# A change to a kernel

A Trainium2 kernel in raw Bass. Each change is traced through the code before it is run; then its result is given, and at the end why.

## The inputs

From the reference program:

~~~python
kernel_name = 'mk_prb_d2_jaxref_r8_a70e6d'
~~~

The reference program's inputs, by name, type and shape:

~~~text
L0_attn_x: float32 [16, 512, 128]
L0_attn_norm_w: float32 [128]
L0_attn_Wq: float32 [128, 128]
L0_attn_Wk: float32 [128, 64]
L0_attn_Wv: float32 [128, 64]
L0_attn_Wo: float32 [128, 128]
L0_attn_gate: float32 []
L0_attn_log_temperature: float32 []
L0_ffn_Wr: float32 [128, 16]
L0_ffn_br: float32 [16]
L0_ffn_W1: float32 [16, 128, 256]
L0_ffn_b1: float32 [16, 256]
L0_ffn_W2: float32 [16, 256, 128]
L0_ffn_b2: float32 [16, 128]
L1_attn_w_q: float32 [128, 128]
L1_attn_w_k: float32 [128, 32]
L1_attn_w_v: float32 [128, 32]
L1_attn_w_o: float32 [128, 128]
L1_attn_g: float32 [128]
L1_ffn_router_w: float32 [8, 128]
L1_ffn_gate_w: float32 [8, 352, 128]
L1_ffn_up_w: float32 [8, 352, 128]
L1_ffn_down_w: float32 [8, 128, 352]
~~~

## The kernel

This version passes the check below. Parts that the changes do not touch are left out, as marked.

~~~python
from contextlib import ExitStack
import numpy as np
import concourse.bass as bass
from concourse import mybir
F32 = mybir.dt.float32
BF16 = mybir.dt.bfloat16
U32 = mybir.dt.uint32
ALU = mybir.AluOpType
ACT = mybir.ActivationFunctionType
AX = mybir.AxisListType.X
P = 128
D = 128
NB, L = 16, 512
T = NB * L
NT = L // P
# ... lines 16 to 22 left out
E1, F1 = 8, 352
FC1 = 3
QKV1 = D + 2 * KV1 * DH1
PRJ1 = QKV1 + E1
GRP = 2 * P
# ... lines 28 to 33 stand in the diff
    def at(self, b):
        self.base, self.n = b * self.per, 0
    def link(self, ins):
        self.n += 1
        ins.then_inc(self.sem, 1)
        self.eng.wait_ge(self.sem, self.base + self.n)
    def link_apart(self, ins):
        self.n += 1
        ins.then_inc(self.sem, 1)
        self.eng.wait_ge(self.sem, self.base + self.n)
        passed(self.eng, self.passed)
    def end(self):
        assert self.n == self.per, (self.sem, self.n, self.per)
def passed(eng, count):
    eng.sem_inc(count, 1)
def allocators(nc, ctx):
    taken = []
    def clear():
        with nc.Block() as block:
            @block.gpsimd
            def _(pool):
                for num in sorted(taken):
                    if num - 1 not in taken:
                        end = next(n for n in range(num, 999) if n not in taken)
                        pool.sem_clear(range(num, end))
    ctx.callback(lambda: clear() if taken else None)
    def sb(name, shape, dt=F32):
        return ctx.enter_context(nc.sbuf_tensor(name, shape, dt))
    def ps(name, shape, dt=F32):
        return ctx.enter_context(nc.psum_tensor(name, shape, dt))
    def sem(name):
        s = ctx.enter_context(nc.semaphore(name))
        taken.append(s.num)
        return s
    return sb, ps, sem
def setup(nc, k, i):
    with ExitStack() as ctx:
        sb, ps, sem = allocators(nc, ctx)
# ... lines 72 to 78 left out
        with nc.Block() as block:
            @block.sync
            def _(sp):
                sp.dma_start(w0[:], i["w0cat"]).then_inc(loaded, 16)
                sp.dma_start(w1[:], i["w1cat"]).then_inc(loaded, 16)
                sp.dma_start(k.wo0[:], i["L0_attn_Wo"]).then_inc(loaded, 16)
                sp.dma_start(k.wo1[:], i["L1_attn_w_o"]).then_inc(loaded, 16)
                sp.dma_start(g0[:], i["norms"]).then_inc(loaded, 16)
                sp.dma_start(k.gate[:], i["gate"]).then_inc(loaded, 16)
                sp.dma_start(k.temp[:], i["logt"]).then_inc(loaded, 16)
                sp.dma_start(k.br0[:], i["br0"]).then_inc(loaded, 16)
                sp.wait_ge(loaded, 8 * 16)
            @block.gpsimd
            def _(pool):
                nc.gpsimd.memset(k.ident_b[:], 0.0)
                nc.gpsimd.memset(k.causal[:], 0.0)
# ... lines 95 to 100 stand in the diff
                                        base=0, pattern=[[-1, P]], channel_multiplier=1).then_inc(pool_made, 1)
                nc.gpsimd.affine_select(out=k.ident_b[:], in_=k.ident_b[:], compare_op=ALU.not_equal, fill=1.0,
                                        base=0, pattern=[[-1, P]], channel_multiplier=1)
                nc.gpsimd.affine_select(out=k.causal[:], in_=k.causal[:], compare_op=ALU.is_ge, fill=-1e30,
                                        base=0, pattern=[[1, P]], channel_multiplier=-1)
                nc.gpsimd.affine_select(out=k.tri[:], in_=k.tri[:], compare_op=ALU.is_gt, fill=0.0,
                                        base=0, pattern=[[1, P]], channel_multiplier=-1).then_inc(pool_made, 1)
                nc.gpsimd.memset(k.ones_b[:], 1.0)
                nc.gpsimd.memset(k.ones_f[:], 1.0)
                nc.gpsimd.memset(k.zeros[:], 0.0).then_inc(pool_made, 1)
            @block.scalar
            def _(act):
                act.wait_ge(loaded, 8 * 16)
                nc.scalar.activation(k.temp[:, 1:2], k.temp[:, 0:1], ACT.Exp).then_inc(act_made, 1)
            @block.vector
            def _(dve):
                dve.wait_ge(loaded, 8 * 16)
                nc.vector.tensor_scalar(k.w0[:, 0:QKV0], w0[:, 0:QKV0], g0[:, 0:1], None, ALU.mult)
                nc.vector.tensor_scalar(k.w1[:, 0:QKV1], w1[:, 0:QKV1], g0[:, 1:2], None, ALU.mult)
# ... lines 120 to 125 stand in the diff
                nc.vector.tensor_scalar(k.run1[:], k.iota[:, 0:E1], float(REG), None, ALU.mult)
                dve.wait_ge(act_made, 1)
                nc.vector.tensor_scalar(k.temp[:, 2:3], k.temp[:, 1:2], -1.0, 80.0, ALU.mult, ALU.add).then_inc(dve_made, 1)
                dve.wait_ge(dve_made, 2)
                nc.vector.tensor_scalar(k.temp[:, 3:4], k.temp[:, 2:3], 0.0, None, ALU.min)
def batch(i, o):
    return 2 * i + o, i + o // 2, o % 2
# ... lines 133 to 143 left out
def layer0_attention(nc, k, x_d, base_d, meta_d, xs_d):
    with ExitStack() as ctx:
        sb, ps, sem = allocators(nc, ctx)
        x = sb("a_x", [P, 2, NT, D])
        xn = sb("a_xn", [P, 2, NT, D])
        xs = sb("a_xs", [P, 2, NT, D])
# ... lines 150 to 169 left out
        bs = sb("a_bs", [P, 2, NT, D])
# ... lines 171 to 182 left out
        meta = sb("a_meta", [P, 2, 4 * NT], U32)
# ... lines 184 to 196 left out
        scattered = k.scattered0
        meta_out = [sem(f"a_meta_out{p}") for p in range(2)]
# ... lines 199 to 201 left out
        dve_ln, dve_qkv, dve_main, pool_ln, pool_fac = (sem(f"a_{n}") for n in ("dve_ln", "dve_qkv", "dve_main", "pool_ln", "pool_fac"))
        with nc.Block() as block:
            @block.vector
            def _(dve):
                nc.vector.memset(kz[:], 0.0).then_inc(x_used, 2)
                nc.vector.memset(ss[:], 0.0)
                nc.vector.memset(mv[:], 0.0).then_inc(exp_done, 2)
                nc.vector.memset(stats[:], 0.0).then_inc(pv_tile, 2 * NT)
                nc.vector.memset(rs[:], 0.0).then_inc(wo_used, 2)
        with nc.Block() as block:
            @block.sync
            def _(sp):
                def load(i, o):
                    b, h, p = batch(i, o)
                    sp.wait_ge(x_used, b + 1)
                    passed(sp, k.passed_sp)
                    sp.dma_start(x[:, p], x_d[bass.ds(b * L, L), :].rearrange("(t p) d -> p t d", p=P)).then_inc(x_in[p], 16)
# ... lines 219 to 223 left out
                def store_base(i, o):
                    b, h, p = batch(i, o)
                    sp.wait_ge(wo_used, b + 3)
                    passed(sp, k.passed_sp)
                    sp.dma_start(base_d[bass.ds(b * L, L), :].rearrange("(t p) d -> p t d", p=P), bs[:, p]).then_inc(base_out[p], 16)
                def body(i, o):
                    prev, nxt, nxt2, nxt3 = flags(i, o)
# ... lines 231 to 245 left out
            def _(dve):
# ... lines 247 to 392 left out
            def _(pool):
# ... lines 394 to 436 left out
                def body(i, o):
                    prev, nxt, nxt2, nxt3 = flags(i, o)
# ... lines 439 to 453 left out
            def _(act):
# ... lines 455 to 490 left out
                def body(i, o):
                    prev, nxt, nxt2, nxt3 = flags(i, o)
# ... lines 493 to 521 left out
            def _(pe):
# ... lines 523 to 592 left out
                def body(i, o):
                    prev, nxt, nxt2, nxt3 = flags(i, o)
# ... lines 595 to 632 left out
                output(0, NB - 1)
PRO_DVE_A = 11
# ... lines 635 to 642 stand in the diff
        self.causal = sb("causal", [P, P], BF16)
        self.tri = sb("tri", [P, P], BF16)
# ... lines 645 to 650 stand in the diff
        self.w0 = sb("w0", [P, PRJ0])
# ... lines 652 to 657 left out
        self.run0 = sb("run0", [P, E0])
# ... lines 659 to 665 stand in the diff
        sb, ps, sem = allocators(nc, ctx)
        chain, fill_ready, zero_out = sem(name + "_chain"), sem(name + "_fill"), sem(name + "_zero")
        fill = sb(name + "_fill", [P, n_exp], U32)
        cnt = sb(name + "_cnt", [P, n_exp])
# ... lines 670 to 673 left out
        before = sb(name + "_before", [P, n_exp])
# ... lines 675 to 679 left out
        live = sb(name + "_live", [P, n_grp])
        with nc.Block() as block:
            def zero_tails(eng, experts):
                eng.wait_ge(fill_ready, 1)
# ... lines 684 to 696 stand in the diff
                c = Chain(dve, chain, 0)
                c.at(0)
                nc.vector.tensor_copy(fill[:], run[:]).then_inc(fill_ready, 1)
# ... lines 700 to 715 left out
                c.link(nc.vector.tensor_reduce(experts[:], begun[:], AX, ALU.add))
                c.link(nc.vector.tensor_reduce(moved[:, 0], move[:], AX, ALU.add))
                nc.vector.tensor_scalar(k.table[:, 0:n_grp, 1], experts[:], float(P), -float(P), ALU.mult, ALU.add)
# ... lines 719 to 731 stand in the diff
        x = sb(name + "_x", [P, NBUF, GT, D])
        w = sb(name + "_w", [P, NBUF, wcols])
        xT = sb(name + "_xT", [P, 2, GRP])
        g = sb(name + "_g", [P, 2, GRP])
        h = sb(name + "_h", [P, 2, chunks, GRP])
        y = sb(name + "_y", [P, NBUF, GT, D])
# ... lines 738 to 751 stand in the diff
            def _(sp):
                def load(j, i, q):
                    row = sp.value_load(k.table[0:1, bass.ds(j, 1), 0], min_val=0, max_val=rows)
# ... lines 755 to 782 stand in the diff
                    j = NBUF * i + q
                    if not (final and q >= NBUF - 2):
                        rows_of(j + 2, i + (q + 2) // NBUF, (q + 2) % NBUF)
                    if not (final and q >= NBUF - 1):
                        up(j + 1, i + (q + 1) // NBUF, (q + 1) % NBUF)
                    down(j, i, q)
                rows_of(0, 0, 0)
                rows_of(1, 0, 1)
                up(0, 0, 0)
                for q in range(NBUF):
                    turn(0, q)
                with eng.Fori(1, last) as i:
                    for q in range(NBUF):
# ... lines 796 to 801 stand in the diff
                    pe.wait_ge(x_in[q], 16 * (i + 1))
                    if not isinstance(j, int) or j >= 2:
                        pe.wait_ge(xT_sb, j - 1)
                    for t in range(GT):
                        last = nc.tensor.transpose(ps_x[q % 2][:, t * P:(t + 1) * P], x[:, q, t, :], k.ident[:])
                    last.then_inc(xT_ps, 1)
                def up(j, i, q):
# ... lines 809 to 818 left out
                def down(j, i, q):
                    pe.wait_ge(h_sb, chunks * (j + 1))
                    if not isinstance(j, int) or j >= 2:
                        pe.wait_ge(y_sb, j - 1)
# ... lines 823 to 827 left out
                    last.then_inc(y_ps, 1)
# ... lines 829 to 836 stand in the diff
                    for c in range(chunks):
# ... lines 838 to 847 left out
                def load_weights(j, q):
                    row = act.value_load(k.table[0:1, bass.ds(j, 1), 1], min_val=0, max_val=(n_exp - 1) * P)
# ... lines 850 to 856 stand in the diff
                    static = isinstance(i, int)
                    if static and i == 0 and q == 0:
                        return
# ... lines 860 to 869 stand in the diff
                    dve.wait_ge(xT_ps, j + 1)
                    if not isinstance(j, int) or j >= 2:
                        dve.wait_ge(h_ps, chunks * (j - 1))
                    nc.vector.tensor_copy(xT[:, q % 2, :], ps_x[q % 2][:, 0:GRP]).then_inc(xT_sb, 1)
                def up(j, i, q):
                    if not gated:
                        return
                    if not isinstance(j, int) or j >= 2:
                        dve.wait_ge(y_ps, j - 1)
                    for c in range(chunks):
                        u = (q * chunks + c) % 4
                        dve.wait_ge(g_sb, chunks * j + c + 1)
# ... lines 882 to 891 stand in the diff
                        nc.vector.tensor_tensor(y[:, q], src, b2, ALU.add).then_inc(y_sb, 1)
                pipeline(dve, rows_of, up, down)
TERMS = 9
SROW = TERMS * DH1
# ... lines 896 to 902 stand in the diff
        xb = sb("c_xb", [P, 2, NT, D])
        mt = sb("c_mt", [P, 2, 4 * NT], U32)
        gy = sb("c_gy", [P, 2, 2 * NT, D])
# ... lines 906 to 916 left out
        rf = sb("c_rf", [P, NT, DH1])
# ... lines 918 to 936 left out
        rcp = sb("c_rcp", [P, NT, HL])
# ... lines 938 to 944 stand in the diff
        oh = sb("c_oh", [P, NT, E1])
        ohb = sb("c_ohb", [P, NT, E1], BF16)
        pos = sb("c_pos", [P, NT, E1])
        ohp = sb("c_ohp", [P, NT, E1])
        slotf = sb("c_slotf", [P, NT])
        sl = sb("c_sl", [P, 2, NT], U32)
        ps_mx = [ps(f"c_ps_mx{n}", [P, L]) for n in range(2)]
        ps_e = ps("c_ps_e", [P, 2, 2, L])
        ps_v = ps("c_ps_v", [P, L])
# ... lines 954 to 963 stand in the diff
            "kT_ps", "kT_sb", "kr_r", "km_r", "kl_r", "kb_r", "qT_ps", "qT_sb", "qr_r", "qm_r", "ql_r")
        (mx_ps, mx_done, mt_ps, sh_ready, s_ps, exp_done, pv, ov_sb, ot_ps, ot_sb, sT_ps, sT_sb, wo_ps, wo_sb,
# ... lines 966 to 973 stand in the diff
                def load(i, o):
                    b, h, p = batch(i, o)
                    if not (isinstance(b, int) and b < 2):
                        sp.wait_ge(comb_done, b - 1)
                        passed(sp, k.passed_sp)
                    sp.dma_start(xb[:, p], base_d[bass.ds(b * L, L), :].rearrange("(t p) d -> p t d", p=P)).then_inc(base_in[p], 16)
                    sp.dma_start(mt[:, p], meta_d[bass.ds(b * P, P), :]).then_inc(meta_in[p], 16)
                def k_stack(i, o):
# ... lines 982 to 991 left out
                    for dst in (kmx, kex):
                        for a in range(3):
                            sp.dma_start(dst[3 * DH1 * a:3 * DH1 * (a + 1), p], kb[:]).then_inc(k_in[p], 16)
                def q_stack(i, o):
# ... lines 996 to 998 left out
                    for t in range(TERMS):
                        sp.dma_start(qst[DH1 * t:DH1 * (t + 1), p], qp[:, t // 3, :]).then_inc(q_in[p], 16)
                def shift(i, o, g):
                    b, h, p = batch(i, o)
                    sp.wait_ge(sh_ready, 4 * b + g + 1)
                    passed(sp, k.passed_sp)
# ... lines 1005 to 1020 stand in the diff
                    if nxt:
                        k_stack(i, o + 1)
# ... lines 1023 to 1033 stand in the diff
                load(0, 0)
                load(0, 1)
                sp.dma_start(rf[:], rf_d.rearrange("(t p) d -> p t d", p=P)).then_inc(const_in, 16)
                sp.wait_ge(made, 3)
                sp.dma_start(kex[SROW:SROW + 2], ones2[:]).then_inc(const_in, 16)
# ... lines 1039 to 1051 stand in the diff
                    b, h, p = batch(i, o)
                    pool.wait_ge(meta_in[p], 16 * (h + 1))
                    if not (isinstance(b, int) and b < 2):
                        pool.wait_ge(comb_done, b - 1)
                    passed(pool, k.passed_pool)
                    for n in range(2 * NT):
                        nc.gpsimd.indirect_dma_start(
                            gy[:, p, n, :], None, ys_d,
                            bass.IndirectOffsetOnAxis(ap=mt[:, p, n:n + 1], axis=0)).then_inc(gathered[p], 16)
                def combine(ln, i, o):
                    b, h, p = batch(i, o)
                    ln.at(b)
                    pool.wait_ge(gathered[p], 16 * 2 * NT * (h + 1))
                    pool.wait_ge(base_in[p], 16 * (h + 1))
# ... lines 1066 to 1070 left out
                    nc.gpsimd.tensor_tensor(x1[:, p], gsum[:], xb[:, p], ALU.add).then_inc(comb_done, 1)
                def norms(ln, i, o):
# ... lines 1073 to 1084 left out
                    nc.gpsimd.tensor_tensor(tmp4[:, 1], r2[:, p], r2[:, p], ALU.mult).then_inc(rstd_ready, 1)
# ... lines 1086 to 1099 left out
                def v_rows(i, o):
                    b, h, p = batch(i, o)
                    pool.wait_ge(prj_sb, NT * (b + 1))
                    pool.wait_ge(pv, 16 * (b - 1) + 2 if not (isinstance(b, int) and b < 1) else 2)
# ... lines 1104 to 1106 left out
                def parts(i, o):
# ... lines 1108 to 1110 left out
                    nc.gpsimd.tensor_tensor(kr[:], k32[:], kh[:], ALU.subtract).then_inc(kr_ready, 1)
                    pool.wait_ge(qT_sb, b + 1)
                    pool.wait_ge(qm_ready, b)
                    nc.gpsimd.tensor_tensor(qr[:], q32[:], qp[:, 0, :], ALU.subtract).then_inc(qr_ready, 1)
                    pool.wait_ge(km_ready, b + 1)
                    pool.wait_ge(kb_ready, b)
                    nc.gpsimd.tensor_tensor(kl[:], kr[:], km[:], ALU.subtract).then_inc(kl_ready, 1)
                    pool.wait_ge(qm_ready, b + 1)
                    nc.gpsimd.tensor_tensor(qp[:, 2, :], qr[:], qp[:, 1, :], ALU.subtract).then_inc(ql_ready, 1)
                def residual(i, o):
# ... lines 1121 to 1123 left out
                    pool.wait_ge(wo_sb, b)
                    nc.gpsimd.tensor_tensor(sx[:], sall[:], xr[:, p], ALU.add).then_inc(sx_ready, 1)
                def scatter(i, o):
                    b, h, p = batch(i, o)
                    pool.wait_ge(slot_ready, b + 1)
                    passed(pool, k.passed_pool)
                    for t in range(NT):
# ... lines 1131 to 1136 stand in the diff
                    if nxt:
                        parts(i, o + 1)
                        v_rows(i, o + 1)
                    if prev:
# ... lines 1141 to 1146 stand in the diff
                    if nxt3:
                        gather(i, o + 3)
                    if nxt2:
                        rotate(i, o + 2)
                gather(0, 0)
                nc.gpsimd.memset(kex[:], 0.0).then_inc(made, 1)
                nc.gpsimd.memset(qk[:], 0.0).then_inc(pv, 2)
                nc.gpsimd.memset(vp[:], 0.0).then_inc(vp_made, 1)
                combine(ln, 0, 0)
                norms(ln, 0, 0)
                pool.wait_ge(vp_made, 1)
                nc.gpsimd.memset(vp[:, :, :, :, DH1:DH1 + 1], 1.0).then_inc(vp_made, 1)
                pool.wait_ge(const_in, 32)
                pool.wait_ge(vp_made, 2)
# ... lines 1161 to 1166 left out
                scatter(0, 0)
                gather(0, 2)
# ... lines 1169 to 1176 stand in the diff
                    b, h, p = batch(i, o)
                    gs = 16 * b + s
# ... lines 1179 to 1188 left out
                def xT_copy(i, o):
# ... lines 1190 to 1192 left out
                    nc.scalar.activation(xnT[:], ps_j[:], ACT.Copy).then_inc(xT_sb, 1)
# ... lines 1194 to 1210 left out
                def qT_copy(i, o):
                    b, h, p = batch(i, o)
                    _, hq, pq = batch(i, o + 1)
# ... lines 1214 to 1224 left out
                def body(i, o):
                    prev, nxt, nxt2, nxt3 = flags(i, o)
# ... lines 1227 to 1255 left out
            def _(dve):
# ... lines 1257 to 1263 left out
                def shifts(i, o, g):
                    b, h, p = batch(i, o)
                    dve.wait_ge(mt_ps, 4 * b + g + 1)
                    if not (isinstance(b, int) and 4 * b + g < 2):
                        dve.wait_ge(sh_in[g % 2], 32 * (2 * b + g // 2))
                    src = ps_j[0:NT * HL, 0:P]
                    nc.vector.tensor_scalar(shb[:, g % 2, 0, :], src, -1.0, None, ALU.mult).then_inc(dve_sh, 1)
                    dve.wait_ge(dve_sh, 4 * b + g + 1)
                    nc.vector.scalar_tensor_tensor(shb[:, g % 2, 1, :], src, -1.0, shb[:, g % 2, 0, :],
                                                   ALU.mult, ALU.subtract).then_inc(sh_ready, 1)
                def normalise(i, o, g):
                    b, h, p = batch(i, o)
                    dve.wait_ge(ot_ps, 4 * b + g + 1)
                    src = ps_j[:].rearrange("p (t h c) -> p t h c", t=NT, h=HL)
# ... lines 1278 to 1280 left out
                    nc.vector.reciprocal(rcp[:], src[:, :, :, DH1]).then_inc(dve_ot, 1)
                    dve.wait_ge(dve_ot, 4 * b + g + 1)
                    nc.vector.tensor_tensor(sall[:, :, 32 * g:32 * (g + 1)].rearrange("p t (h d) -> p t h d", h=HL),
                                            src[:, :, :, 0:DH1], rcp[:].unsqueeze(3).to_broadcast([P, NT, HL, DH1]),
                                            ALU.mult).then_inc(ot_sb, 1)
                def output(i, o):
# ... lines 1287 to 1295 stand in the diff
                        dve.wait_ge(sx_ready, b - 1)
                    dve.wait_ge(comb_done, b + 1)
# ... lines 1298 to 1303 left out
                def k_join(i, o):
                    b, h, p = batch(i, o)
                    _, hq, pq = batch(i, o + 1)
                    if not (isinstance(b, int) and b < 1):
                        dve.wait_ge(k_in[pq], 16 * 6 * hq)
# ... lines 1309 to 1337 left out
                def slots(i, o):
# ... lines 1339 to 1346 left out
                    dve.wait_ge(rank_used, b + 1)
# ... lines 1348 to 1354 stand in the diff
                def statistics(i, o):
                    b, h, p = batch(i, o)
                    ln.at(b)
# ... lines 1358 to 1366 left out
                def normal_rows(i, o):
                    b, h, p = batch(i, o)
                    dve.wait_ge(rstd_ready, b + 1)
                    dve.wait_ge(scattered[p], 16 * NT * h)
# ... lines 1371 to 1380 left out
                def body(i, o):
                    prev, nxt, nxt2, nxt3 = flags(i, o)
# ... lines 1383 to 1435 left out
            def _(pe):
# ... lines 1437 to 1542 left out
                def body(i, o):
                    prev, nxt, nxt2, nxt3 = flags(i, o)
# ... lines 1545 to 1601 left out
                values(0, NB - 1, 15)
# ... lines 1603 to 1661 stand in the diff
    base = dram("base", [T, D])
# ... lines 1663 to 1682 stand in the diff
    ang = (np.arange(L, dtype=np.float32)[:, None] * theta[None, :]).astype(np.float32)
    sign = np.where(np.arange(L) % 2 == 1, -1.0, 1.0).astype(np.float32)
    return (np.cos(ang) + sign[:, None] * np.sin(ang)).astype(np.float32)
def laid_out(a):
# ... lines 1687 to 1692 left out
    down = np.zeros((E1, FC1 * P, D), a["L1_ffn_down_w"].dtype)
# ... lines 1694 to 1715 left out
def kernel(**inputs):
    import concourse.bacc as bacc
    from concourse.bass_utils import run_bass_kernel_spmd
# ... lines 1719 to 1725 stand in the diff
~~~

## The check

Each version is built for the chip and then run in the instruction-level simulator with its race detector on. The run must end, and the outputs must be finite and agree with the reference within bounds. A version can fail by a data race, a semaphore race, a deadlock, NaN or inf, wrong values, a read of memory that it has not written, or a refusal by the build. The simulator fills memory that was never written with NaN and refuses most reads of bytes that still belong to an earlier tile. The race detector takes semaphore waits and drains, with what follows from them, as order. Queue order serves between TensorE's matmuls and transposes, except in the row-tile case below; on another engine it does not order a compute instruction's write after an earlier compute instruction's read, whatever the distance. It also counts as data races, when nothing orders them, two engines on one PSUM bank and 32-partition quadrant, reads included; two matmuls from different row tiles of one tiling mode into one bank and quadrant; and two Pool instructions in which different Q7 cores both read or both write the same 16 partitions, the cores being counted from each operand's start partition. A wait on an engine's compute instruction covers its earlier compute instructions. Most reads of SBUF or PSUM bytes last written under another tensor's name are refused, padding included.

## Change 1, to the kernel above

~~~diff
--- before.py
+++ after.py
@@ -28,6 +28,7 @@
 REG = T + GRP
 NG0 = 2 * T // GRP + E0
 NG1 = T // GRP + E1
+NBUF = 8
 class Chain:
     def __init__(self, eng, sem, per, passed_count=None):
         self.eng, self.sem, self.per, self.passed = eng, sem, per, passed_count
@@ -95,6 +96,9 @@
                 nc.gpsimd.memset(k.ident[:], 0.0).then_inc(pool_made, 1)
                 nc.gpsimd.memset(k.tri[:], 1.0).then_inc(pool_made, 1)
                 nc.gpsimd.memset(k.mhalf[:], -0.5)
+                nc.gpsimd.memset(k.pads[:], 0.0)
+                nc.gpsimd.iota(k.pad_ids[:], pattern=[[1, GRP // P]], base=T, channel_multiplier=GRP // P)
+                nc.gpsimd.iota(k.token_i[:], pattern=[[P, NT]], base=0, channel_multiplier=1)
                 nc.gpsimd.iota(k.iota_i[:], pattern=[[1, 128]], base=0, channel_multiplier=0).then_inc(pool_made, 1)
                 pool.wait_ge(pool_made, 3)
                 nc.gpsimd.affine_select(out=k.ident[:], in_=k.ident[:], compare_op=ALU.not_equal, fill=1.0,
@@ -120,6 +124,8 @@
                 nc.vector.tensor_copy(k.w0[:, QKV0:PRJ0], w0[:, QKV0:PRJ0])
                 nc.vector.tensor_copy(k.w1[:, QKV1:PRJ1], w1[:, QKV1:PRJ1])
                 dve.wait_ge(pool_made, 3)
+                nc.vector.tensor_copy(k.pads[:, :, D].bitcast(mybir.dt.int32), k.pad_ids[:])
+                nc.vector.tensor_copy(k.token[:], k.token_i[:])
                 nc.vector.tensor_copy(k.iota[:], k.iota_i[:]).then_inc(dve_made, 1)
                 dve.wait_ge(dve_made, 1)
                 nc.vector.tensor_scalar(k.run0[:], k.iota[:, 0:E0], float(REG), None, ALU.mult)
@@ -635,8 +641,9 @@
 class Kept:
     def __init__(self, nc, ctx):
         sb, _, sem = allocators(nc, ctx)
-        self.scattered0, self.gathered1, self.scattered1 = ([sem(f"{n}{p}") for p in range(2)] for n in ("scat0_", "gath1_", "scat1_"))
-        self.gathered2 = [sem(f"gath2_{q}") for q in range(4)]
+        self.scattered0, self.gathered1, self.scattered1, self.based = (
+            [sem(f"{n}{p}") for p in range(2)] for n in ("scat0_", "gath1_", "scat1_", "based_"))
+        self.put = [sem(f"put{q}") for q in range(NBUF)]
         self.passed_dve, self.passed_pool, self.passed_sp = (sem(f"passed_{e}") for e in ("dve", "pool", "sp"))
         self.ident = sb("ident", [P, P])
         self.ident_b = sb("ident_b", [P, P], BF16)
@@ -645,6 +652,10 @@
         self.ones_b = sb("ones_b", [P, P], BF16)
         self.ones_f = sb("ones_f", [P, DH0])
         self.zeros = sb("zeros", [P, GRP // P * D])
+        self.pads = sb("pads", [P, GRP // P, D + 1])
+        self.pad_ids = sb("pad_ids", [P, GRP // P], mybir.dt.int32)
+        self.token_i = sb("token_i", [P, NT], mybir.dt.int32)
+        self.token = sb("token", [P, NT])
         self.mhalf = sb("mhalf", [P, 32])
         self.iota_i = sb("iota_i", [P, 128], mybir.dt.int32)
         self.iota = sb("iota", [P, 128])
@@ -659,7 +670,7 @@
         self.step = sb("step", [P, E0])
         self.run1 = sb("run1", [P, E1])
         self.table = sb("table", [P, max(NG0, NG1), 2], mybir.dt.int32)
-def group_table(nc, k, run, n_exp, n_grp, xs_d, name):
+def group_table(nc, k, run, n_exp, n_grp, xs_d, name, base_d=None):
     spare = n_exp * REG
     steps = T // GRP
     with ExitStack() as ctx:
@@ -684,13 +695,19 @@
                 for e in experts:
                     row = eng.value_load(fill[0:1, e:e + 1], min_val=0, max_val=n_exp * REG - GRP)
                     eng.dma_start(xs_d[bass.ds(row, GRP), :].rearrange("(p t) d -> p (t d)", p=P), k.zeros[:]).then_inc(zero_out, 16)
+                    if base_d is not None:
+                        eng.dma_start(base_d[bass.ds(row, GRP), :].rearrange("(p t) d -> p (t d)", p=P),
+                                      k.pads[:].rearrange("p t d -> p (t d)")).then_inc(zero_out, 16)
             @block.sync
             def _(sp):
                 zero_tails(sp, range(0, n_exp, 2))
-                sp.wait_ge(zero_out, 16 * (n_exp + 1))
+                sp.wait_ge(zero_out, 16 * (n_exp + 1) * (1 if base_d is None else 2))
             @block.scalar
             def _(act):
                 act.dma_start(xs_d[spare:spare + GRP, :].rearrange("(p t) d -> p (t d)", p=P), k.zeros[:]).then_inc(zero_out, 16)
+                if base_d is not None:
+                    act.dma_start(base_d[spare:spare + GRP, :].rearrange("(p t) d -> p (t d)", p=P),
+                                  k.pads[:].rearrange("p t d -> p (t d)")).then_inc(zero_out, 16)
                 zero_tails(act, range(1, n_exp, 2))
             @block.vector
             def _(dve):
@@ -719,13 +736,13 @@
                 c.link(nc.vector.scalar_tensor_tensor(moved[:, 1], k.iota[:, 0:n_grp], float(GRP), moved[:, 0], ALU.mult, ALU.add))
                 c.link(nc.vector.scalar_tensor_tensor(moved[:, 2], moved[:, 1], -float(spare), live[:], ALU.add, ALU.mult))
                 nc.vector.tensor_scalar(k.table[:, 0:n_grp, 0], moved[:, 2], float(spare), None, ALU.add)
-def expert_ffn(nc, k, layer, xs_d, ys_d, w_d, meta_d, n_slots, name):
+def expert_ffn(nc, k, layer, xs_d, ys_d, w_d, name, meta_d=None, base_d=None):
     gated = layer == 1
     n_exp, n_grp, chunks = (E1, NG1, FC1) if gated else (E0, NG0, F0 // P)
     wup = (2 if gated else 1) * chunks * P
     wcols = w_d.shape[1]
     GT = GRP // P
-    NBUF = 8
+    n_slots = 2 * NT
     rows = n_exp * REG
     with ExitStack() as ctx:
         sb, ps, sem = allocators(nc, ctx)
@@ -738,14 +755,19 @@
         ps_x = [ps(f"{name}_ps_x{n}", [P, 512]) for n in range(2)]
         ps_h = [ps(f"{name}_ps_h{n}", [P, 2, GRP]) for n in range(4)]
         ps_y = [ps(f"{name}_ps_y{n}", [P, 512]) for n in range(2)]
-        meta = sb(name + "_meta", [P, NB, meta_d.shape[1]], U32)
-        slot = sb(name + "_slot", [P, NB, n_slots])
-        down_by = sb(name + "_down_by", [P, 2, NB, n_slots])
-        total = sb(name + "_total", [P, 2, NB, n_slots])
+        if gated:
+            base = sb(name + "_base", [P, NBUF, GT, D + 1])
+            base_in = [sem(f"{name}_base_in{n}") for n in range(NBUF)]
+        else:
+            meta = sb(name + "_meta", [P, NB, 4 * NT], U32)
+            slot = sb(name + "_slot", [P, NB, n_slots])
+            down_by = sb(name + "_down_by", [P, 2, NB, n_slots])
+            total = sb(name + "_total", [P, 2, NB, n_slots])
         meta_in, meta_new, meta_out, pool_chain = (sem(f"{name}_{n}") for n in ("meta_in", "meta_new", "meta_out", "pool_chain"))
         x_in = [sem(f"{name}_x_in{n}") for n in range(NBUF)]
         w_in = [sem(f"{name}_w_in{n}") for n in range(NBUF)]
-        y_out = [sem(f"{name}_y_out{n}") for n in range(NBUF)]
+        y_out = k.put if gated else [sem(f"{name}_y_out{n}") for n in range(NBUF)]
+        y_dmas = 16 * GT if gated else 16
         xT_ps, xT_sb, h_ps, g_sb, h_sb, y_ps, y_sb = (sem(f"{name}_{n}") for n in ("xT_ps", "xT_sb", "h_ps", "g_sb", "h_sb", "y_ps", "y_sb"))
         with nc.Block() as block:
             @block.sync
@@ -755,28 +777,21 @@
                     if not (isinstance(i, int) and i == 0):
                         sp.wait_ge(y_sb, j - NBUF + 1)
                     sp.dma_start(x[:, q], xs_d[bass.ds(row, GRP), :].rearrange("(t p) d -> p t d", p=P)).then_inc(x_in[q], 16)
+                    if gated:
+                        if not (isinstance(i, int) and i == 0):
+                            sp.wait_ge(y_out[q], y_dmas * i)
+                        sp.dma_start(base[:, q], base_d[bass.ds(row, GRP), :].rearrange("(t p) d -> p t d", p=P)).then_inc(base_in[q], 16)
                 for q in range(NBUF):
                     load(q, 0, q)
-                sp.dma_start(meta[:], meta_d.rearrange("(b p) c -> p b c", p=P)).then_inc(meta_in, 16)
+                if not gated:
+                    sp.dma_start(meta[:], meta_d.rearrange("(b p) c -> p b c", p=P)).then_inc(meta_in, 16)
                 with sp.Fori(1, n_grp // NBUF) as i:
                     for q in range(NBUF):
                         load(NBUF * i + q, i, q)
-                sp.wait_ge(meta_new, 1)
-                sp.dma_start(meta_d.rearrange("(b p) c -> p b c", p=P), meta[:]).then_inc(meta_out, 16)
-                sp.wait_ge(meta_out, 16)
-            @block.gpsimd
-            def _(pool):
-                c = Chain(pool, pool_chain, 0)
-                c.at(0)
-                pool.wait_ge(meta_in, 16)
-                nc.gpsimd.memset(total[:, 1], 0.0)
-                c.link(nc.gpsimd.tensor_copy(slot[:], meta[:, :, 0:n_slots]))
-                for e in range(n_exp):
-                    c.link(nc.gpsimd.tensor_scalar(down_by[:, e % 2], slot[:], float(e * REG), k.step[:, e:e + 1],
-                                                   ALU.is_ge, ALU.mult))
-                    c.link(nc.gpsimd.tensor_tensor(total[:, e % 2], total[:, 1 - e % 2], down_by[:, e % 2], ALU.add))
-                c.link(nc.gpsimd.tensor_tensor(down_by[:, 0], slot[:], total[:, (n_exp - 1) % 2], ALU.subtract))
-                nc.gpsimd.tensor_copy(meta[:, :, 0:n_slots], down_by[:, 0]).then_inc(meta_new, 1)
+                if not gated:
+                    sp.wait_ge(meta_new, 1)
+                    sp.dma_start(meta_d.rearrange("(b p) c -> p b c", p=P), meta[:]).then_inc(meta_out, 16)
+                    sp.wait_ge(meta_out, 16)
             def pipeline(eng, rows_of, up, down):
                 last = n_grp // NBUF - 1
                 def turn(i, q, final=False):
@@ -796,6 +811,35 @@
                         turn(i, q)
                 for q in range(NBUF):
                     turn(last, q, True)
+            def nothing(j, i, q):
+                pass
+            @block.gpsimd
+            def _(pool):
+                def put_rows(j, i, q):
+                    pool.wait_ge(y_sb, j + 1)
+                    passed(pool, k.passed_pool)
+                    for t in range(GT):
+                        nc.gpsimd.indirect_dma_start(
+                            ys_d, bass.IndirectOffsetOnAxis(ap=base[:, q, t, D:D + 1].bitcast(U32), axis=0),
+                            y[:, q, t, :], None).then_inc(y_out[q], 16)
+                def move_slots():
+                    c = Chain(pool, pool_chain, 0)
+                    c.at(0)
+                    pool.wait_ge(meta_in, 16)
+                    nc.gpsimd.memset(total[:, 1], 0.0)
+                    c.link(nc.gpsimd.tensor_copy(slot[:], meta[:, :, 0:n_slots]))
+                    for e in range(n_exp):
+                        c.link(nc.gpsimd.tensor_scalar(down_by[:, e % 2], slot[:], float(e * REG), k.step[:, e:e + 1],
+                                                       ALU.is_ge, ALU.mult))
+                        c.link(nc.gpsimd.tensor_tensor(total[:, e % 2], total[:, 1 - e % 2], down_by[:, e % 2], ALU.add))
+                    c.link(nc.gpsimd.tensor_tensor(down_by[:, 0], slot[:], total[:, (n_exp - 1) % 2], ALU.subtract))
+                    nc.gpsimd.tensor_copy(meta[:, :, 0:n_slots], down_by[:, 0]).then_inc(meta_new, 1)
+                if gated:
+                    pipeline(pool, nothing, nothing, put_rows)
+                    for q in range(NBUF):
+                        pool.wait_ge(y_out[q], y_dmas * (n_grp // NBUF))
+                else:
+                    move_slots()
             @block.tensor
             def _(pe):
                 def rows_of(j, i, q):
@@ -829,8 +873,6 @@
                 pipeline(pe, rows_of, up, down)
             @block.scalar
             def _(act):
-                def rows_of(j, i, q):
-                    pass
                 def up(j, i, q):
                     if not isinstance(j, int) or j >= 2:
                         act.wait_ge(y_ps, j - 1)
@@ -850,7 +892,8 @@
                     act.dma_start(w[:, q], w_d[bass.ds(row, P), :]).then_inc(w_in[q], 16)
                 def store(j, q, more):
                     act.wait_ge(y_sb, j + 1)
-                    act.dma_start(ys_d[bass.ds(j * GRP, GRP), :].rearrange("(t p) d -> p t d", p=P), y[:, q]).then_inc(y_out[q], 16)
+                    if not gated:
+                        act.dma_start(ys_d[bass.ds(j * GRP, GRP), :].rearrange("(t p) d -> p t d", p=P), y[:, q]).then_inc(y_out[q], 16)
                     if more:
                         load_weights(j + NBUF, q)
                 def down(j, i, q):
@@ -860,10 +903,11 @@
                     store(j - 1, (q - 1) % NBUF, not (static and i == n_grp // NBUF - 1 and q > 0))
                 for q in range(NBUF):
                     load_weights(q, q)
-                pipeline(act, rows_of, up, down)
+                pipeline(act, nothing, up, down)
                 store(n_grp - 1, NBUF - 1, False)
-                for q in range(NBUF):
-                    act.wait_ge(y_out[q], 16 * (n_grp // NBUF))
+                if not gated:
+                    for q in range(NBUF):
+                        act.wait_ge(y_out[q], y_dmas * (n_grp // NBUF))
             @block.vector
             def _(dve):
                 def rows_of(j, i, q):
@@ -882,10 +926,11 @@
                         nc.vector.tensor_tensor(h[:, q % 2, c, :], ps_h[u][:, 1, :], g[:, u % 2, :], ALU.mult).then_inc(h_sb, 1)
                 def down(j, i, q):
                     dve.wait_ge(y_ps, j + 1)
-                    dve.wait_ge(y_out[q], 16 * i)
+                    dve.wait_ge(y_out[q], y_dmas * i)
                     src = ps_y[q % 2][:, 0:GRP].rearrange("p (t d) -> p t d", t=GT)
                     if gated:
-                        nc.vector.tensor_copy(y[:, q], src).then_inc(y_sb, 1)
+                        dve.wait_ge(base_in[q], 16 * (i + 1))
+                        nc.vector.tensor_tensor(y[:, q], src, base[:, q, :, 0:D], ALU.add).then_inc(y_sb, 1)
                     else:
                         b2 = w[:, q, wcols - D:wcols].unsqueeze(1).to_broadcast([P, GT, D])
                         dve.wait_ge(w_in[q], 16 * (i + 1))
@@ -896,7 +941,7 @@
 KROWS = 96
 QSCALE = float(D) ** -0.5
 PRO_DVE_C, LN_DVE_C, LN_POOL_C = 9, 1, 8
-def layer1_attention(nc, k, ys_d, base_d, meta_d, rf_d, base2_d, meta2_d, xs2_d):
+def layer1_attention(nc, k, ys_d, base_d, meta_d, rf_d, base2_d, xs2_d):
     HL = KV1
     with ExitStack() as ctx:
         sb, ps, sem = allocators(nc, ctx)
@@ -938,7 +983,7 @@
         sall = sb("c_sall", [P, NT, D])
         sT = sb("c_sT", [P, L])
         sx = sb("c_sx", [P, NT, D])
-        bs = sb("c_bs", [P, 2, NT, D])
+        bs = sb("c_bs", [P, 2, NT, D + 1])
         mx8 = sb("c_mx8", [P, NT, 8])
         ix8 = sb("c_ix8", [P, NT, 8], U32)
         ixf = sb("c_ixf", [P, NT])
@@ -954,10 +999,10 @@
         ps_j = ps("c_ps_j", [P, L])
         def sems(*names):
             return [sem("c_" + n) for n in names]
-        gathered, scattered = k.gathered1, k.scattered1
-        base_in, meta_in, k_in, q_in, sh_in, base2_out, meta2_out = (
+        gathered, scattered, based = k.gathered1, k.scattered1, k.based
+        base_in, meta_in, k_in, q_in, sh_in = (
             [sem(f"c_{n}{p}") for p in range(2)]
-            for n in ("base_in", "meta_in", "k_in", "q_in", "sh_in", "base2_out", "meta2_out"))
+            for n in ("base_in", "meta_in", "k_in", "q_in", "sh_in"))
         (comb_done, stats_ready, rstd_ready, xn_ready, xr_ready, xT_ps, xT_sb, proj_ps, prj_sb, qk_ready, v_ready,
          kT_ps, kT_sb, kr_ready, km_ready, kl_ready, kb_ready, qT_ps, qT_sb, qr_ready, qm_ready, ql_ready) = sems(
             "comb", "stats_r", "rstd_r", "xn_r", "xr_r", "xT_ps", "xT_sb", "proj", "prj_sb", "qk_r", "v_r",
@@ -966,8 +1011,8 @@
          sx_ready, oh_ready, rank_ps, rank_used, slot_ready, const_in) = sems(
             "mx_ps", "mx_done", "mt_ps", "sh_r", "s_ps", "exp", "pv", "ov_sb", "ot_ps", "ot_sb", "sT_ps", "sT_sb",
             "wo_ps", "wo_sb", "sx_r", "oh_r", "rank_ps", "rank_u", "slot_r", "const")
-        dve_pro, dve_ln, dve_sh, dve_ot, pool_ln, made, vp_made = sems(
-            "dve_pro", "dve_ln", "dve_sh", "dve_ot", "pool_ln", "made", "vp_made")
+        dve_pro, dve_ln, dve_sh, dve_ot, pool_ln, made, vp_made, next_tokens = sems(
+            "dve_pro", "dve_ln", "dve_sh", "dve_ot", "pool_ln", "made", "vp_made", "next_tokens")
         with nc.Block() as block:
             @block.sync
             def _(sp):
@@ -1005,16 +1050,6 @@
                     for n in range(2):
                         sp.dma_start(qst[SROW + n:SROW + n + 1, p, HL * g:HL * (g + 1), :],
                                      shb[:, g % 2, n, :]).then_inc(sh_in[g % 2], 16)
-                def store_slots(i, o):
-                    b, h, p = batch(i, o)
-                    sp.wait_ge(slot_ready, b + 1)
-                    passed(sp, k.passed_sp)
-                    sp.dma_start(meta2_d[bass.ds(b * P, P), :], sl[:, p]).then_inc(meta2_out[p], 16)
-                def store_base(i, o):
-                    b, h, p = batch(i, o)
-                    sp.wait_ge(wo_sb, b + 1)
-                    passed(sp, k.passed_sp)
-                    sp.dma_start(base2_d[bass.ds(b * L, L), :].rearrange("(t p) d -> p t d", p=P), bs[:, p]).then_inc(base2_out[p], 16)
                 def body(i, o):
                     prev, nxt, nxt2, nxt3 = flags(i, o)
                     shift(i, o, 1)
@@ -1023,11 +1058,7 @@
                         q_stack(i, o + 1)
                     if nxt3:
                         load(i, o + 3)
-                    if prev:
-                        store_base(i, o - 1)
                     shift(i, o, 2)
-                    if nxt:
-                        store_slots(i, o + 1)
                     shift(i, o, 3)
                     if nxt:
                         shift(i, o + 1, 0)
@@ -1039,13 +1070,8 @@
                 load(0, 2)
                 k_stack(0, 0)
                 q_stack(0, 0)
-                store_slots(0, 0)
                 shift(0, 0, 0)
                 bodies(sp, body)
-                store_base(0, NB - 1)
-                for p in range(2):
-                    sp.wait_ge(base2_out[p], 16 * (NB // 2))
-                    sp.wait_ge(meta2_out[p], 16 * (NB // 2))
             @block.gpsimd
             def _(pool):
                 def gather(i, o):
@@ -1131,6 +1157,14 @@
                         nc.gpsimd.indirect_dma_start(
                             xs2_d, bass.IndirectOffsetOnAxis(ap=sl[:, p, t:t + 1], axis=0),
                             xn[:, p, t, :], None).then_inc(scattered[p], 16)
+                def scatter_base(i, o):
+                    b, h, p = batch(i, o)
+                    pool.wait_ge(wo_sb, b + 1)
+                    passed(pool, k.passed_pool)
+                    for t in range(NT):
+                        nc.gpsimd.indirect_dma_start(
+                            base2_d, bass.IndirectOffsetOnAxis(ap=sl[:, p, t:t + 1], axis=0),
+                            bs[:, p, t, :], None).then_inc(based[p], 16)
                 ln = Chain(pool, pool_ln, LN_POOL_C, k.passed_pool)
                 def body(i, o):
                     prev, nxt, nxt2, nxt3 = flags(i, o)
@@ -1141,6 +1175,9 @@
                         residual(i, o - 1)
                     if nxt2:
                         combine(ln, i, o + 2)
+                    if prev:
+                        scatter_base(i, o - 1)
+                    if nxt2:
                         norms(ln, i, o + 2)
                     if nxt:
                         scatter(i, o + 1)
@@ -1169,8 +1206,10 @@
                 rotate(0, 1)
                 bodies(pool, body)
                 residual(0, NB - 1)
+                scatter_base(0, NB - 1)
                 for p in range(2):
                     pool.wait_ge(scattered[p], 16 * NT * (NB // 2))
+                    pool.wait_ge(based[p], 16 * NT * (NB // 2))
             @block.scalar
             def _(act):
                 def exps(i, o, s, half):
@@ -1287,9 +1326,12 @@
                     b, h, p = batch(i, o)
                     dve.wait_ge(wo_ps, b + 1)
                     dve.wait_ge(sx_ready, b + 1)
-                    dve.wait_ge(base2_out[p], 16 * h)
-                    nc.vector.tensor_tensor(bs[:, p].rearrange("p t d -> p (t d)"), ps_j[:],
-                                            sx[:].rearrange("p t d -> p (t d)"), ALU.add).then_inc(wo_sb, 1)
+                    dve.wait_ge(based[p], 16 * NT * h)
+                    dve.wait_ge(next_tokens, b)
+                    nc.vector.tensor_copy(bs[:, p, :, D].bitcast(U32), k.token[:])
+                    nc.vector.tensor_scalar(k.token[:], k.token[:], float(L), None, ALU.add).then_inc(next_tokens, 1)
+                    nc.vector.tensor_tensor(bs[:, p, :, 0:D], ps_j[:].rearrange("p (t d) -> p t d", t=NT), sx[:],
+                                            ALU.add).then_inc(wo_sb, 1)
                 def keep_x1(i, o):
                     b, h, p = batch(i, o)
                     if not (isinstance(b, int) and b < 2):
@@ -1348,7 +1390,7 @@
                     pro.link(nc.vector.tensor_tensor(ohp[:], oh[:], pos[:], ALU.mult))
                     pro.link(nc.vector.tensor_reduce(slotf[:], ohp[:], AX, ALU.add))
                     dve.wait_ge(scattered[p], 16 * NT * h)
-                    dve.wait_ge(meta2_out[p], 16 * h)
+                    dve.wait_ge(based[p], 16 * NT * h)
                     nc.vector.tensor_copy(sl[:, p], slotf[:]).then_inc(slot_ready, 1)
                     pro.end()
                 ln = Chain(dve, dve_ln, LN_DVE_C, k.passed_dve)
@@ -1603,59 +1645,6 @@
                 free = token_rows((ot_sb, 4 * NB - 1), 0, NB - 1, 3)
                 free = s_rows(free, 0, NB - 1)
                 s_project(free, 0, NB - 1)
-def output_rows(nc, k, ys2_d, base2_d, meta2_d, out_d):
-    NBUF = 4
-    with ExitStack() as ctx:
-        sb, ps, sem = allocators(nc, ctx)
-        xb = sb("o_xb", [P, NBUF, NT, D])
-        sl = sb("o_sl", [P, NBUF, NT], U32)
-        gy = sb("o_gy", [P, NBUF, NT, D])
-        ob = sb("o_ob", [P, NBUF, NT, D])
-        gathered = k.gathered2
-        base_in, slot_in, stored = ([sem(f"o_{n}{q}") for q in range(NBUF)] for n in ("base_in", "slot_in", "stored"))
-        added = sem("o_added")
-        with nc.Block() as block:
-            @block.sync
-            def _(sp):
-                def load(b, i, q):
-                    if not isinstance(i, int):
-                        sp.wait_ge(added, b - NBUF + 1)
-                        passed(sp, k.passed_sp)
-                    sp.dma_start(sl[:, q], meta2_d[bass.ds(b * P, P), :]).then_inc(slot_in[q], 16)
-                    sp.dma_start(xb[:, q], base2_d[bass.ds(b * L, L), :].rearrange("(t p) d -> p t d", p=P)).then_inc(base_in[q], 16)
-                for q in range(NBUF):
-                    load(q, 0, q)
-                with sp.Fori(1, NB // NBUF) as i:
-                    for q in range(NBUF):
-                        load(NBUF * i + q, i, q)
-            @block.gpsimd
-            def _(pool):
-                with pool.Fori(0, NB // NBUF) as i:
-                    for q in range(NBUF):
-                        pool.wait_ge(slot_in[q], 16 * (i + 1))
-                        pool.wait_ge(added, NBUF * i)
-                        passed(pool, k.passed_pool)
-                        for t in range(NT):
-                            nc.gpsimd.indirect_dma_start(
-                                gy[:, q, t, :], None, ys2_d,
-                                bass.IndirectOffsetOnAxis(ap=sl[:, q, t:t + 1], axis=0)).then_inc(gathered[q], 16)
-            @block.vector
-            def _(dve):
-                with dve.Fori(0, NB // NBUF) as i:
-                    for q in range(NBUF):
-                        dve.wait_ge(base_in[q], 16 * (i + 1))
-                        dve.wait_ge(gathered[q], 16 * NT * (i + 1))
-                        dve.wait_ge(stored[q], 16 * i)
-                        nc.vector.tensor_tensor(ob[:, q], gy[:, q], xb[:, q], ALU.add).then_inc(added, 1)
-            @block.scalar
-            def _(act):
-                with act.Fori(0, NB // NBUF) as i:
-                    for q in range(NBUF):
-                        b = NBUF * i + q
-                        act.wait_ge(added, b + 1)
-                        act.dma_start(out_d[bass.ds(b * L, L), :].rearrange("(t p) d -> p t d", p=P), ob[:, q]).then_inc(stored[q], 16)
-                for q in range(NBUF):
-                    act.wait_ge(stored[q], 16 * (NB // NBUF))
 def build(nc, i, out):
     def dram(name, shape, dt=F32):
         return nc.dram_tensor(name, shape, dt, kind="Internal").ap()
@@ -1663,20 +1652,17 @@
     meta = dram("meta", [NB * P, 4 * NT], U32)
     xs = dram("xs", [E0 * REG + GRP, D])
     ys = dram("ys", [NG0 * GRP, D])
-    base2 = dram("base2", [T, D])
-    meta2 = dram("meta2", [NB * P, NT], U32)
+    base2 = dram("base2", [E1 * REG + GRP, D + 1])
     xs2 = dram("xs2", [E1 * REG + GRP, D])
-    ys2 = dram("ys2", [NG1 * GRP, D])
     with ExitStack() as ctx:
         k = Kept(nc, ctx)
         setup(nc, k, i)
         layer0_attention(nc, k, i["x"], base, meta, xs)
         group_table(nc, k, k.run0, E0, NG0, xs, "gt0")
-        expert_ffn(nc, k, 0, xs, ys, i["we0"], meta, 2 * NT, "f0")
-        layer1_attention(nc, k, ys, base, meta, i["rf"], base2, meta2, xs2)
-        group_table(nc, k, k.run1, E1, NG1, xs2, "gt1")
-        expert_ffn(nc, k, 1, xs2, ys2, i["we1"], meta2, NT, "f1")
-        output_rows(nc, k, ys2, base2, meta2, out)
+        expert_ffn(nc, k, 0, xs, ys, i["we0"], "f0", meta_d=meta)
+        layer1_attention(nc, k, ys, base, meta, i["rf"], base2, xs2)
+        group_table(nc, k, k.run1, E1, NG1, xs2, "gt1", base2)
+        expert_ffn(nc, k, 1, xs2, out, i["we1"], "f1", base_d=base2)
 def rotary_factors():
     d = np.arange(DH1)
     theta = np.power(np.float32(10000.0), (-2.0 * (d // 2) / DH1).astype(np.float32)).astype(np.float32)
@@ -1719,7 +1705,7 @@
     nc = bacc.Bacc("TRN2", target_bir_lowering=False, num_devices=1)
     arrays = {f"in_{n}": v for n, v in laid_out({n: np.asarray(v) for n, v in inputs.items()}).items()}
     aps = {n[3:]: nc.dram_tensor(n, v.shape, mybir.dt.from_np(v.dtype), kind="ExternalInput").ap() for n, v in arrays.items()}
-    out = nc.dram_tensor("out", (T, D), F32, kind="ExternalOutput").ap()
+    out = nc.dram_tensor("out", (T + GRP, D), F32, kind="ExternalOutput").ap()
     build(nc, aps, out)
     r = run_bass_kernel_spmd(nc, [arrays], core_ids=[0])
-    return r.results[0]["out"].reshape(NB, L, D)
+    return r.results[0]["out"][:T].reshape(NB, L, D)
~~~

### Trace

1. The diff, hunk by hunk.
 - `NBUF = 8` becomes global. Setup adds `k.pads` [128,2,129], `pad_ids`, `token_i` and `token`.
 - `Kept` drops `gathered2`, adds semaphores `based` (2) and `put` (8), and the four buffers.
 - `group_table` takes `base_d` and writes pad rows to it; the final `zero_out` wait doubles.
 - `expert_ffn`: layer 1 gets `base` [128,8,2,129], `base_in`, `y_out = k.put`, `y_dmas = 32`. Pool runs `put_rows`, which scatters `y` to `out`; the ACT store is kept for layer 0 only; DVE adds `base`.
 - `layer1_attention`: `bs` has 129 columns. `store_slots` and `store_base` leave SP; `scatter_base` joins Pool. `output` writes a token column and advances `k.token`; `slots` waits on `based`.
 - `output_rows` is removed. `base2` becomes [E1*REG+256, 129]; `out` gets T+256 rows, sliced on return.

2. Setup: who writes the new bytes first? The `pads` memset and the `pad_ids` and `token_i` iotas precede the `iota_i` iota, whose `.then_inc(pool_made, 1)` is the third increment of the first group. DVE does `dve.wait_ge(pool_made, 3)` before `tensor_copy(k.pads[:, :, D].bitcast(int32), k.pad_ids[:])`. That wait covers the earlier Pool instructions, so memset then column write is ordered. The column is [128,2] at step 129, 4 bytes per element, so the bitcast keeps the shape. Values are T+2p+t, that is 8192 to 8447, below 2^24. `token_i` gives 128t+p, matching `"(t p) d -> p t d"`. Closed.

3. Pad rows in `group_table`. For 8 experts, `zero_out` gets 8+1 zero DMAs and 8+1 pad DMAs, 16 each: 288. The wait is 16*9*2 = 288. Closed. `(p t)` stores id T+o at row fill+o. The tail of a group therefore has distinct ids, and the spare group has T to T+255; each is inside the T+256 rows of `out`. The bounds hold.

4. Space. `base` costs 8*2*129*4 = 8256 bytes per partition in layer 1's FFN, where `meta`, `slot`, `down_by` and `total` leave. With `x` 8192, `y` 8192, `xT` 2048, `g` 2048, `h` 6144 and `w` at 8*wcols*4 (about 36 KiB if wcols is 1152), the sum is far from the limit. `bs` grows by 32 bytes.

5. `put_rows`, first trip: j=0, q=0. Pool waits `y_sb >= 1`, then two scatters of [128,128] by `base[:, 0, t, 128:129]`. `base[:,0]` was loaded by SP with `base_in[0]` at 16; DVE waited 16*(0+1) before its add, and Pool waited on that add, so the index read is ordered transitively. Reload at i=1: SP waits `y_out[0] >= 32`, both scatters complete. DVE rewrites `y[:,0]` at i=1 after `y_out[0] >= 32*1`. Middle trip i=2: 64. The last i is 4, as n_grp = 40 and last = 4; the final wait is 32*5 = 160. The counts agree.

6. Does the cycle SP–Pool–DVE stall? SP at j=8 waits `y_sb >= 1`, then `y_out[0] >= 32`; both follow group 0 only. `base_in[0] = 32` is needed by DVE at j=8, after that load. No cycle. Layer 0 keeps the earlier Pool chain as `move_slots` with the same `meta` waits.

7. Do two scatters hit the same `out` rows? The last group of each expert with a partial tail writes pad rows starting at T, and spare groups all write T to T+255. `put_rows(j)` and `put_rows(j+1)` have only the `y_sb` wait between them, no `y_out` wait. The Trainium skill's DMA page says two DMAs through one engine are unordered and only the completion semaphore orders them. The values are zeros either way and the rows are cut off, so the result is unharmed; whether the detector resolves indirect indices to rows is not printed. Nothing orders these writes, so this remains a possible data race.

8. `scatter_base`: it waits `wo_sb >= b+1`, reads `bs[:, p, t, :]` and `sl[:, p, t]`, and raises `based[p]` by 64 per batch. The `bs` rewrite at b+2 waits `based[p] >= 64*h`: b=2 gives h=1, 64. `sl` rewrite in `slots` waits the same. In the Pool body, `scatter_base(o-1)` precedes `scatter(o+1)`, so batch b-1 is out before Pool needs slots of b+1. The position of `slots` against `output` in the DVE body is left out, so a deadlock there is neither shown nor excluded.

9. `output` on DVE, batch 0:
 - `dve.wait_ge(next_tokens, b)`, value 0, passes.
 - `tensor_copy(bs[:, 0, :, D].bitcast(U32), k.token[:])` reads `k.token`; it has no increment.
 - `tensor_scalar(k.token[:], k.token[:], float(L), None, ALU.add)` writes `k.token` and raises `next_tokens`.
 Is the write ordered after the copy's read? No wait or drain stands between the two lines. The check states that on an engine other than TensorE queue order does not order a write after an earlier read, whatever the distance. The `next_tokens` wait comes before the copy and orders the previous batch's write before this read: for b=1 it waits 1, b=15 it waits 15. It never separates the copy from the following `tensor_scalar`. Both touch the same 128x4 fp32 of `token`. The increment on `tensor_scalar` fires after its own write, too late to help. So an unordered write-after-read stands in every batch, from batch 0.

10. Other accesses of that stretch. `bs` column D and columns 0 to 127 are disjoint writes, and `wo_sb` on the last op covers the column write too. `ps_j` and `sx` are read as in the removed add, with one PSUM input. These close.

11. Weighing. Shapes, first writers, counts and bounds hold, and no build refusal shows. The `k.token` pair is met on every schedule in layer 1's first `output`, before the FFN's repeated pad rows. The values would probably be right, but the forecast is that the detector reports a data race between the copy's read of `token` and the in-place advance.

Verdict before the run: it fails with a data race (chance of passing: 12 in 100).

### Result

The version failed with a data race.

~~~text
RaceCondition: Single-core race (core 0)
WRITE(out) without proper synchronization with prior op WRITE(out) that updates put3 to 16, but this WRITE only waited on put3 >= 0. Both are SDMA packets (numbered per (queue, engine) ring, over the whole run, in the order their producers registered them): prior is packet #390 on SWDGE queue 0 (qPoolDynamic) engine 11; current is packet #399 on SWDGE queue 0 (qPoolDynamic) engine 0: different SDMA engines of one queue, and nothing but a waited semaphore orders packets across engines. Remedy: wait the earlier DMA's semaphore before issuing the later one, or keep every packet of one destination [cut]
Prior Instruction I-14932 :  PL DMACopy out=[dt.float32@out_set:[[128, 8448], [1, 128]]] in=[dt.float32@f1_y_set+768:[[2048, 128], [1, 128]], dt.uint32@f1_base_set+902:[[2064, 128], [1, 1]], R[Pool_last_index_14930]] queue=qPoolDynamic mode=Copy oob_is_err=True cce_op=AluOpType.bypass single_packet=False ant_dge_precooked=False  update:S[put3]+=16
Current Instruction I-14967 :  PL DMACopy out=[dt.float32@out_set:[[128, 8448], [1, 128]]] in=[dt.float32@f1_y_set+1920:[[2048, 128], [1, 128]], dt.uint32@f1_base_set+2063:[[2064, 128], [1, 1]], R[Pool_last_index_14965]] queue=qPoolDynamic mode=Copy oob_is_err=True cce_op=AluOpType.bypass single_packet=False ant_dge_precooked=False  update:S[put7]+=16
~~~

## Trying a fix

Step 7 found this fault. In the message, group 3's t=0 scatter (`put3`) and group 7's t=1 scatter (`put7`) both write rows of `out`, with `put3 >= 0` waited. Only pad ids, from T upward, repeat across groups. Each group must follow the preceding group's full count.

~~~diff
--- before.py
+++ after.py
@@ -818,4 +818,5 @@
                 def put_rows(j, i, q):
                     pool.wait_ge(y_sb, j + 1)
+                    pool.wait_ge(y_out[(q - 1) % NBUF], y_dmas * (i if q == 0 else i + 1))
                     passed(pool, k.passed_pool)
                     for t in range(GT):
~~~

Each group waits for its predecessor's 32 increments, and q=0 takes `put[7]` at 32*i, so all repeated pad writes are ordered by induction. Within one group the ids are distinct. The waits count only DMAs already issued, so no cycle arises. The remaining risk is a fault on later trips, or the pair of step 9; the latter weighs little, since the run had already reached layer 1's FFN without reporting it. Chance of passing: 80 in 100.

The patched version passed the check.

The run confirms that waiting for the preceding group's 32 increments removes the reported race; the patched version was not run on a chip. The patch cures the fault but adds more order than needed. "Each group must follow the preceding group's full count" is too strong: groups without pads write distinct rows. The overlap between groups' scatters is given up. Distinct ids for each expert's pads would need a larger `out`, and would not separate the spare groups, which all load the same rows at `spare`.

## Why change 1 failed

The rule that decides stands in the message, `nothing but a waited semaphore orders packets across engines`; the Trainium skill's DMA page says the same. Before the change, ACT stored each group to its own rows, `ys_d[bass.ds(j * GRP, GRP), :]`, so no two groups shared a destination.

A chip would likely not be harmed: whichever write lands, the rows lie at T and above and `[:T]` discards them (not run).

The trace in hindsight. The outcome was right, but the verdict rested on a wrong cause. Step 7 held the real one, "Nothing orders these writes", and step 11 ranked it second.

False: step 11, "the detector reports a data race between the copy's read of `token` and the in-place advance". Layer 1's attention runs before the FFN, yet no report named `token`. The patched version keeps both `k.token` lines unchanged and passes, so the checker accepts that pair; no printed line shows why. Step 9's "No wait or drain" matches the printed lines, but its conclusion, "an unordered write-after-read stands in every batch", is not one that the check reports.

On step 7's doubt, the detector very likely resolves indirect indices to rows: the report picks groups 3 and 7, not neighbouring ones, and the patched version passes although the two scatters of one group stay unordered. The recounts of 288, 8256, 160 and 64 hold. Step 8 left DVE order open; the patched version runs to the end.

To carry over. When a change turns an ordered store into a scatter by stored ids, check whether padding ids repeat across groups, and whether each pair of scatters to a shared row has a waited semaphore, even when the values are discarded.
